# A change to a kernel

A Trainium2 kernel in raw Bass. Each change is traced through the code before it is run; then its result is given, and at the end why.

## The inputs

From the reference program:

~~~python
kernel_name = 'mk_flamingo_gated_d4_seqx_r4_3864b2'
~~~

The reference program's inputs, by name, type and shape:

~~~text
x: float32 [8, 256, 512]
ctx_2048: float32 [8, 256, 512]
g_xattn: float32 [4]
g_ffn: float32 [4]
L0_xattn_w: float32 [512]
L0_xattn_u: float32 [512]
L0_ffn_w_gate_up: float32 [2816, 512]
L0_ffn_w_down: float32 [512, 1408]
L0_ffn_norm_weight: float32 [512]
L1_xattn_Wq: float32 [512, 512]
L1_xattn_Wg: float32 [512, 512]
L1_xattn_bg: float32 [512]
L1_xattn_Wkv: float32 [1024, 512]
L1_xattn_Wo: float32 [512, 512]
L1_ffn_ln_gamma: float32 [512]
L1_ffn_ln_beta: float32 [512]
L1_ffn_spline_bases: float32 [64, 8, 16]
L1_ffn_spline_slopes: float32 [64, 8, 16]
L1_ffn_output_scale: float32 [64]
L2_xattn_time_decay: float32 [512]
L2_xattn_time_first: float32 [512]
L2_ffn_router_w: float32 [8, 512]
L2_ffn_down_w: float32 [8, 16, 512]
L2_ffn_up_w: float32 [8, 512, 16]
L3_xattn_decay: float32 []
L3_xattn_W_in: float32 [512, 512]
L3_xattn_b_in: float32 [512]
L3_xattn_W_out: float32 [512, 512]
L3_xattn_b_out: float32 [512]
L3_xattn_gamma: float32 [512]
L3_xattn_beta: float32 [512]
L3_ffn_Wq: float32 [512, 512]
L3_ffn_keys: float32 [4, 128, 2, 64]
L3_ffn_e_down: float32 [4096, 512]
L3_ffn_e_up: float32 [4096, 512]
~~~

## The kernel

This version passes the check below. Parts that the changes do not touch are left out, as marked.

~~~python
from contextlib import ExitStack
import concourse.bass as bass
from concourse import mybir
ALU = mybir.AluOpType
ACT = mybir.ActivationFunctionType
F32 = mybir.dt.float32
BF16 = mybir.dt.bfloat16
F32R = mybir.dt.float32r
U32 = mybir.dt.uint32
AX = mybir.AxisListType
P = 128
B, T, D = 8, 256, 512
N = B * T
NT = N // P
DC = D // P
TB = T // P
# ... lines 17 to 32 left out
        self.sems, self.before = [], Phase.last
    def sb(self, name, shape, dt=F32):
        return self.ctx.enter_context(self.nc.sbuf_tensor(f"{self.name}_{name}", shape, dt))
# ... lines 36 to 98 left out
def wkv_phase(nc, R, A, name, gate, w_name, u_name, KV=None, rows_dram=None, raw=None, wu=None):
    ph = Phase(nc, name)
    first = KV is not None
    X, ident, tg, stats = R["X"], R["ident"], R["tg"], R["stats"]
    HD = 32
    SHIFT, CAP = 20.0, 62.0
    GT = NT // 4 if first else NT
    NG = NT // GT
    m, var, rstd, w1, w2, nm = (ph.sb(n, [P, NT]) for n in ("m", "var", "rstd", "w1", "w2", "nm"))
    root = w2 if first else ph.sb("root", [P, NT])
    w, u = wu or (ph.sb("w", [P, DC]), ph.sb("u", [P, DC]))
    a, eu, kb, lam, ntg = (ph.sb(n, [P, DC]) for n in ("a", "eu", "kb", "lam", "ntg"))
    V = [ph.sb(f"V{k}", [P, DC, T]) for k in range(3)]
# ... lines 112 to 118 stand in the diff
    wu_in, v_in = ph.sem("wu_in"), [ph.sem(f"v_in{k}") for k in range(3)]
    step, var_ready, lnv_ready, rooted, nm_ready = (ph.sem(n) for n in ("step", "var", "lnv", "rooted", "nm"))
    made, w_min, w_ready, u_ready, edge = (ph.sem(n) for n in ("made", "w_min", "w_ready", "u_ready", "edge"))
    xn_ready, turned, ek_ready, ev_ready, q_ready, p_ready = (ph.sem(n) for n in ("xn", "turned", "ek", "ev", "q", "p"))
    den_ready, s_ready, p0_ready, ln_ready, r_ready = (ph.sem(n) for n in ("den", "s", "p0", "ln", "r"))
    t_ready, m_ready, y_ready, yT_ready, x_ready = (ph.sem(n) for n in ("t", "mr", "y", "yT", "x"))
    own = not first
    if own:
        rowsum, part = ph.sb("rowsum", [P, NT]), ph.sb("part", [P, 1])
        dev = [ph.sb(f"dev{j}", [P, D], BF16) for j in range(TB)]
        part_made, mean_ready, dev_ready = ph.sem("part"), ph.sem("mean"), ph.sem("dev")
# ... lines 130 to 132 left out
    if first:
        g = ph.sb("g", [P, 8])
        W, LT, tio = ph.sb("W", [P, DC, 2 * D]), ph.sb("LT", [P, DC, T]), ph.sb("tio", [P, T])
        E = [ph.sb(f"E{h}", [P, DC, T]) for h in range(2)]
# ... lines 137 to 148 left out
        zeroed, gated, filled, kc_ready, kb_ready, E_ready, EV_ready = (
            ph.sem(n) for n in ("zeroed", "gated", "filled", "kc", "kb_c", "E", "EV"))
# ... lines 151 to 161 left out
    def _(sp):
        ctxT = A["ctxT"].rearrange("(c p) n -> p c n", p=P)
        def load_v(b):
            sp.dma_start(V[b % 3][:, :, :], ctxT[:, :, b * T:(b + 1) * T]).then_inc(v_in[b % 3], 16)
# ... lines 166 to 206 left out
        for b in range(3, B + 3):
# ... lines 208 to 214 left out
            sp.wait_ge(s_ready, b - 2)
# ... lines 216 to 225 left out
    def _(pe):
        ph.tidy(pe)
        def turn(b):
            pe.wait_ge(xn_ready, b + 1)
            if b >= KS:
                pe.wait_ge(kc_ready if first else ek_ready, b + 1 - KS)
            for c in range(DC):
                for j in range(TB):
                    last = pe.transpose(k_ps[b % KS][:, c, j * P:(j + 1) * P], xn[b % 2][:, j, c * P:(c + 1) * P], ident[:, :])
            last.then_inc(turned, 1)
        def turn_back(b):
            pe.wait_ge(y_ready, b + 1)
            for j in range(TB):
                if b and first:
                    pe.wait_ge(x_ready, TB * (b - 1) + j + 1)
# ... lines 241 to 246 left out
                last.then_inc(yT_ready, 1)
        def begin_x(b):
            for j in range(TB):
                if b:
                    pe.wait_ge(x_ready, TB * (b - 1) + j + 1)
                pe.matmul(y_ps[j][:, :, :].rearrange("p c n -> p (c n)"), lhsT=ident[:, :], rhs=X[:, TB * b + j, :],
                          start=True, stop=False)
        def project_k(b, j):
            if j == 0:
                pe.wait_ge(v_in[b % 3], 16 * (b // 3 + 1))
            if b:
                pe.wait_ge(sk_ready, 2 * (b - 1) + j + 1)
            for c in range(DC):
                last = pe.matmul(kp_ps[j][:, :], lhsT=V[b % 3][:, c, j * P:(j + 1) * P], rhs=W[:, c, 0:D],
                                 start=(c == 0), stop=(c == DC - 1))
            last.then_inc(kp_ready, 1)
        def project_v(b, j):
            if 2 * b + j:
                pe.wait_ge(sv_ready, 2 * b + j)
            for c in range(DC):
                last = pe.matmul(vp_ps[:, :], lhsT=V[b % 3][:, c, j * P:(j + 1) * P], rhs=W[:, c, D:2 * D],
# ... lines 268 to 333 left out
    def _(act):
        def roots(k):
            sl = slice(k * GT, (k + 1) * GT)
# ... lines 337 to 340 left out
        def normalise(b):
            if b % (GT // TB) == 0:
                act.wait_ge(nm_ready, b // (GT // TB) + 1)
            if b >= 2:
                act.wait_ge(turned, b - 1)
            for j in range(TB):
                t = TB * b + j
                last = act.activation(xn[b % 2][:, j, :], X[:, t, :], ACT.Identity, bias=nm[:, t:t + 1], scale=rstd[:, t:t + 1])
            last.then_inc(xn_ready, 1)
        def weigh(b):
            h = b % 2
            if b >= 2:
                act.wait_ge(q_ready, b - 1)
                act.wait_ge(ev_ready, b - 1)
                if not first:
                    act.wait_ge(den_ready, b - 1)
            if first:
                act.wait_ge(kb_ready, b + 1)
                act.activation(ek[h][:, :, :], ek[h][:, :, :], ACT.Exp, bias=kb[:, 0:1]).then_inc(ek_ready, 1)
                act.activation(E[h][:, :, :], E[h][:, :, :], ACT.Exp, bias=kb[:, 0:1]).then_inc(E_ready, 1)
            else:
                act.wait_ge(turned, b + 1)
                for c in range(DC):
                    last = act.activation(ek[h][:, c, :], k_ps[b % KS][:, c, :], ACT.Exp, bias=kb[:, c:c + 1])
                last.then_inc(ek_ready, 1)
        def first_column(b):
            act.wait_ge(v_in[b % 3], 16 * (b // 3 + 1))
            if b:
                act.wait_ge(s_ready, b)
# ... lines 370 to 379 stand in the diff
        def keep_x(b):
            for j in range(TB):
                t = TB * b + j
                act.wait_ge(yT_ready, t + 1)
                whole = y_ps[j][:, :, :].rearrange("p c n -> p (c n)")
                if b < B - 1:
                    act.activation(X[:, t, :], whole, ACT.Copy, accum_out=rowsum[:, t:t + 1]).then_inc(x_ready, 1)
                else:
                    act.activation(X[:, t, :], whole, ACT.Copy).then_inc(x_ready, 1)
        def deviate(b):
            act.wait_ge(mean_ready, b + 1)
            for j in range(TB):
                t = TB * b + j
                if b:
                    act.wait_ge(dev_ready, t + 1 - TB)
# ... lines 395 to 420 left out
        def keep(b, k):
            act.wait_ge(S_ready, 2 * b + k + 1)
            for n in range(P // HD):
                d = slice(n * HD, (n + 1) * HD)
# ... lines 425 to 496 left out
    def _(pool):
        if first:
            pool.memset(ident[:, :], 0.0).then_inc(zeroed, 1)
            pool.iota(tio[:, :], pattern=[[1, T]], base=0, channel_multiplier=0, allow_small_or_imprecise_dtypes=True).then_inc(edge, 1)
            pool.wait_ge(zeroed, 1)
            pool.affine_select(out=ident[:, :], in_=ident[:, :], compare_op=ALU.not_equal, fill=1.0, base=0,
                               pattern=[[-1, P]], channel_multiplier=1).then_inc(zeroed, 1)
            pool.memset(R["ones"][:, :], 1.0)
            pool.memset(R["magic"][:, 0:1], MAGIC)
            pool.memset(R["magic"][:, 1:2], -MAGIC)
# ... lines 507 to 520 stand in the diff
            sl = slice(k * GT, (k + 1) * GT)
            if first:
                dve.wait_ge(x_in[k], 16)
                for t in range(k * GT, (k + 1) * GT):
                    last = dve.bn_stats(stats[:, t, :], X[:, t, :])
                last.then_inc(step, 1)
                n += 1
                dve.wait_ge(step, n)
            n = row_chain(dve, stats[:, sl, :], m[:, sl], var[:, sl], w1[:, sl], w2[:, sl], step, n)
            dve.wait_ge(step, n)
            dve.sem_inc(var_ready, 1)
# ... lines 532 to 538 left out
            dve.scalar_tensor_tensor(nm[:, sl], m[:, sl], -1.0, rstd[:, sl], ALU.mult, ALU.mult).then_inc(nm_ready, 1)
            if own:
                dve.memset(stats[:, sl, 5:6], 0.0)
            return n + 3
        def make_keys(b):
            h = b % 2
            dve.wait_ge(turned, b + 1)
            dve.tensor_tensor(ek[h][:, :, :], k_ps[0][:, :, :], LT[:, :, :], ALU.add).then_inc(kc_ready, 1)
            dve.wait_ge(kc_ready, b + 1)
            if b >= 2:
                dve.wait_ge(s_ready, b - 1)
# ... lines 550 to 562 stand in the diff
            for c in range(DC):
# ... lines 564 to 573 stand in the diff
            dve.wait_ge(ev_ready, b + 1)
            if b:
                dve.wait_ge(s_ready, b)
            for c in range(DC):
                last = dve.tensor_tensor_scan(p[:, c, 1:T], a[:, c:c + 1].to_broadcast([P, T - 1]), ev[:, c, 0:T - 1],
                                              0.0, ALU.mult, ALU.add)
# ... lines 580 to 596 stand in the diff
                dve.tensor_tensor(s[:, :, :], E[h][:, :, :], p[:, :, :], ALU.add).then_inc(s_ready, 1)
            else:
                for c in range(DC):
                    last = dve.scalar_tensor_tensor(s[:, c, :], ev[:, c, :], eu[:, c:c + 1], p[:, c, :], ALU.mult, ALU.add)
# ... lines 601 to 609 stand in the diff
            dve.wait_ge(m_ready, b + 1)
            dve.scalar_tensor_tensor(y[:, :, :], den[:, :, :], -2.0, y[:, :, :], ALU.add, ALU.mult).then_inc(y_ready, 1)
        def add_to_x(b):
            for j in range(TB):
                t = TB * b + j
                dve.wait_ge(yT_ready, t + 1)
                dve.scalar_tensor_tensor(X[:, t, :], y_ps[j][:, :, :].rearrange("p c n -> p (c n)"),
                                         ntg[:, 0:1], X[:, t, :], ALU.mult, ALU.add).then_inc(x_ready, 1)
            for j in range(TB):
                t = TB * b + j
                dve.wait_ge(x_ready, t + 1)
# ... lines 621 to 643 left out
            at += 2
            dve.wait_ge(step, at)
            make_keys(0)
        else:
            dve.tensor_scalar(kb[:, :], u[:, :], SHIFT + 19.0, 83.0, ALU.max, ALU.min).then_inc(made, 1)
            dve.wait_ge(made, 1)
            dve.tensor_scalar(kb[:, :], kb[:, :], -1.0, 19.0, ALU.mult, ALU.add).then_inc(u_ready, 1)
            dve.tensor_scalar(u[:, :], u[:, :], 83.0, None, ALU.min).then_inc(u_ready, 1)
            dve.tensor_scalar(turner[:, :], ident[:, :], tg[:, gate:gate + 1], -1.0, ALU.mult, ALU.mult).then_inc(turner_made, 1)
            at = row_group(0, 0)
# ... lines 654 to 660 stand in the diff
            dve.tensor_scalar(ntg[:, 0:1], tg[:, gate:gate + 1], -1.0, None, ALU.mult).then_inc(step, 1)
            at += 1
        for i in range(B):
            if first and 0 < i < B - 1:
                make_keys(i + 1)
            sums(i)
            if first:
                context(i, 0)
            ratio(i)
            if first and i:
                add_to_x(i - 1)
            if first:
# ... lines 673 to 680 stand in the diff
        else:
            for t in range(NT - TB, NT):
                dve.wait_ge(x_ready, t + 1)
                dve.bn_stats(stats[:, t, :], X[:, t, :])
    ph.end()
def ternary_phase(nc, R, A, wgu_q, holes, unit, wgu, wd, sums):
    ph = Phase(nc, "ternary")
    F = A["L0_ffn_w_downT"].shape[0]
    FC = F // P
    tot, scale = ph.sb("tot", [P, 2]), ph.sb("scale", [P, 2])
# ... lines 691 to 700 left out
    def _(pe):
        pe.matmul(s_ps[:, :], lhsT=R["ones"][:, :], rhs=sums[:, :], start=True, stop=True).then_inc(added, 1)
        ph.tidy(pe)
    @block.scalar
    def _(act):
# ... lines 706 to 708 left out
        for n, (w, q, _) in enumerate(parts[own:]):
# ... lines 710 to 712 left out
            elif n:
# ... lines 714 to 716 left out
    def _(dve):
# ... lines 718 to 738 left out
        for n in range(own):
# ... lines 740 to 744 left out
            elif n == 1:
# ... lines 746 to 748 left out
def bitnet_phase(nc, R, A, wgu_q, wd_q, unit, hq, Wh, Wl, Wr, bg, gate):
    ph = Phase(nc, "L0f")
    X, identb, tg, stats, magic = R["X"], R["identb"], R["tg"], R["stats"], R["magic"]
# ... lines 752 to 778 left out
    h_turned, hqT_ready, o_ready, x_ready, st_ready = (ph.pair_sem(n) for n in ("h_turned", "hqT", "o", "x", "st"))
# ... lines 780 to 799 left out
    def _(pe):
# ... lines 801 to 827 left out
        def down(n, h):
            pe.wait_ge(hqT_ready, n + 3)
            pe.wait_ge(x_ready, n + 2)
# ... lines 831 to 895 left out
    def _(pool):
# ... lines 897 to 906 left out
        def one(n, h):
            pool.wait_ge(hk_ready, n + 3)
            pool.wait_ge(h_turned, n + 1)
            pool.tensor_tensor(hq[h][:, :], hid[h][:, :], magic[:, 1:2].to_broadcast([P, F]), ALU.add).then_inc(hq_ready, 1)
# ... lines 911 to 923 left out
    def _(dve):
        count_from_two(dve, xn_ready, am_ready, ac_ready, as_ready, xm_ready, hid_ready, hm_ready, hc_ready, hr_ready, hs_ready, hk_ready, x_ready, st_ready)
# ... lines 926 to 1002 left out
        def out(n, h):
            dve.wait_ge(o_ready, n + 3)
            dve.wait_ge(hs_ready, n + 3)
            dve.scalar_tensor_tensor(X[:, n, :], o_ps[:, :], at(s, n, 7), X[:, n, :], ALU.mult, ALU.add).then_inc(x_ready, 1)
        def measure(n, h):
            dve.wait_ge(x_ready, n + 3)
# ... lines 1009 to 1038 left out
def linear_attention_phase(nc, R, A, KV, Wh, Wl, bg, gate, room):
    ph = Phase(nc, "L1x")
    X, ident, tg, stats = R["X"], R["ident"], R["tg"], R["stats"]
    EPS, HD = 1e-6, 32
    CH = 2 * T
# ... lines 1044 to 1057 left out
    g_ps, d_ps, n_ps = ph.ps("g_ps", [P, CH]), ph.ps("d_ps", [P, 2, T]), ph.ps("n_ps", [P, 2, T])
# ... lines 1059 to 1061 left out
    qp_ready, gp_ready, r_ready, e_ready, q_ready, eg_ready = (ph.sem(n) for n in ("qp", "gp", "r", "e", "q", "eg"))
    nd_ready, dn_ready, dp_ready, rd_ready, ag_ready = (ph.sem(n) for n in ("nd", "dn", "dp", "rd", "ag"))
    agh_ready, agl_ready, o_ready, x_ready = (ph.sem(n) for n in ("agh", "agl", "o", "x"))
    block = ph.start()
    def since(eng, sem, value):
        if value > 0:
            eng.wait_ge(sem, value)
    @block.gpsimd
    def _(pool):
# ... lines 1071 to 1073 left out
        for u in range(NU):
            since(pool, nd_ready, DC * (u - 1))
            for b in range(2):
                g = slice((2 * u + b) * DC, (2 * u + b + 1) * DC)
                for n in range(P // HD):
                    d = slice(n * HD, (n + 1) * HD)
                    pool.tensor_copy(kv[u % 2][d, b, :, 0, d], KV[d, g, 0:HD])
                    last = pool.tensor_copy(kv[u % 2][d, b, :, 1, d], KV[d, g, HD:HD + 1].to_broadcast([HD, DC, HD]))
            last.then_inc(kv_ready, 1)
    @block.tensor
    def _(pe):
# ... lines 1085 to 1098 left out
        def attend(s):
            u, o = s // DC, s % DC
            pe.wait_ge(q_ready, s + 1)
# ... lines 1102 to 1104 left out
            for a, out in ((1, d_ps), (0, n_ps)):
                for b in range(2):
                    last = pe.matmul(out[:, b, :], lhsT=kv[u % 2][:, b, o, a, :], rhs=q[s % 2][:, b * T:(b + 1) * T],
                                     start=True, stop=True)
            last.then_inc(nd_ready, 1)
        def put_out(k):
            u, j = k // UT, k % UT
            pe.wait_ge(agl_ready, DC * (u + 1))
            since(pe, x_ready, k - 1)
# ... lines 1114 to 1120 left out
        for s in range(NS):
            u, o = s // DC, s % DC
            pe.wait_ge(xl_ready, UT * (u + 1))
            since(pe, q_ready, s - 1)
# ... lines 1125 to 1135 left out
    def _(act):
# ... lines 1137 to 1141 left out
        def keys(s):
            act.wait_ge(qp_ready, s + 1)
            since(act, q_ready, s - 1)
            act.activation(e[s % 2][:, :], q_ps[s % 2][:, :], ACT.Relu, scale=-1.0).then_inc(r_ready, 1)
            act.wait_ge(r_ready, s + 1)
# ... lines 1147 to 1151 left out
        def sums(s):
            act.wait_ge(nd_ready, s + 1)
            since(act, ag_ready, s - 1)
            act.activation(dn[s % 2][:, :], d_ps[:, :, :].rearrange("p b t -> p (b t)"), ACT.Identity, bias=eps[:, 0:1]).then_inc(dn_ready, 1)
# ... lines 1156 to 1168 left out
        for s in range(NS):
# ... lines 1170 to 1176 left out
            sums(s)
        high_out(NS - 1)
    @block.vector
    def _(dve):
# ... lines 1181 to 1183 left out
        def low_x(k):
            u, j = k // UT, k % UT
            dve.wait_ge(xh_ready, k + 1)
            c = slice(j * P, (j + 1) * P)
            dve.tensor_tensor(xl[u % 2][:, :, c], t_ps[:, :, :], xh[u % 2][:, :, c].bitcast(F32), ALU.subtract).then_inc(xl_ready, 1)
        def queries(s):
            dve.wait_ge(e_ready, s + 1)
            since(dve, nd_ready, s - 1)
            dve.scalar_tensor_tensor(q[s % 2][:, :], q_ps[s % 2][:, :], 0.0, e[s % 2][:, :], ALU.max, ALU.add).then_inc(q_ready, 1)
# ... lines 1193 to 1207 left out
        def add_to_x(k):
            dve.wait_ge(o_ready, k + 1)
            dve.scalar_tensor_tensor(X[:, k, :], o_ps[k % 2][:, :], tg[:, gate:gate + 1], X[:, k, :], ALU.mult, ALU.add).then_inc(x_ready, 1)
        def measure(k):
            dve.wait_ge(x_ready, k + 1)
# ... lines 1213 to 1265 left out
def spline_phase(nc, R, A, gate, mean, tw, tu):
    ph = Phase(nc, "L1f")
    X, ident, ones, tg, stats = R["X"], R["ident"], R["ones"], R["tg"], R["stats"]
# ... lines 1269 to 1289 left out
    rowsum, dev = ph.sb("rowsum", [P, NT]), [ph.sb(f"dev{h}", [P, D], BF16) for h in range(2)]
    mean_ready, dev_ready = ph.sem("mean"), ph.sem("dev")
# ... lines 1292 to 1301 left out
        ph.sem(n) for n in ("nm", "own", "sigs", "xn", "x_turned", "sgT", "scored"))
# ... lines 1303 to 1307 left out
    put_ready, x_ready, st_ready = ph.sem("put"), ph.pair_sem("x"), ph.pair_sem("st")
    C, Wi, Wo = ph.sb("C", [P, NT, D]), ph.sb("Wi", [P, DC, D]), ph.sb("Wo", [P, DC, D])
    K, rr, rt, wc = ph.sb("K", [P, 2]), ph.sb("rr", [P, T]), ph.sb("rt", [P, T]), ph.sb("wc", [P, TB + 1])
# ... lines 1311 to 1315 left out
        ph.sem(n) for n in ("kept", "wsel", "summed", "copied", "turned", "turned_back", "mixed", "mixed_back", "proj"))
# ... lines 1317 to 1319 left out
    def _(sp):
# ... lines 1321 to 1325 left out
        sp.dma_start(TAB[:, SC:SC + 1], A["L1_ffn_output_scale"].unsqueeze(1)).then_inc(tab_in, 16)
# ... lines 1327 to 1418 left out
    def _(act):
# ... lines 1420 to 1459 left out
        for t in range(NT - 1):
            act.wait_ge(x_ready, t + 3)
            act.activation(stats[:, t, 1:5:3], rowsum[:, t:t + 1].to_broadcast([P, 2]), ACT.Copy, scale=1.0 / D).then_inc(mean_ready, 1)
            act.wait_ge(mean_ready, t + 1)
# ... lines 1464 to 1471 left out
    def _(dve):
        count_from_two(dve, x_ready, st_ready)
# ... lines 1474 to 1500 left out
        dve.tensor_tensor(sigs[:, :, :], own[:, :, :], ss[:, 0, :].unsqueeze(2).to_broadcast([P, DC, NTL]), ALU.mult).then_inc(sigs_ready, 1)
# ... lines 1502 to 1505 left out
        for k in range(2):
            s = slice(k * H, (k + 1) * H)
            dve.wait_ge(scored, 2 * (k + 1))
            link(dve.tensor_reduce(CS[:, s, :], ts_ps[k][:, :, :].rearrange("p t (c a) -> p (t c) a", a=SL), AX.X, ALU.add))
            link(dve.scalar_tensor_tensor(CS[:, s, :], CS[:, s, :], 8.0, cio[:, :].unsqueeze(1).to_broadcast([P, H, NCL]), ALU.mult, ALU.add))
            link(dve.scalar_tensor_tensor(TS[:, s, :], ts_ps[k][:, :, :], 8.0,
                                          tio[:, :, :].rearrange("p a b -> p (a b)").unsqueeze(1).to_broadcast([P, H, NTL]), ALU.mult, ALU.add))
            link(dve.scalar_tensor_tensor(TS[:, s, :].rearrange("p t (c a) -> p (t c) a", a=SL),
                                          CS[:, s, :].rearrange("p t c -> p (t c)").unsqueeze(2).to_broadcast([P, H * NCL, SL]), 256.0,
                                          TS[:, s, :].rearrange("p t (c a) -> p (t c) a", a=SL), ALU.mult, ALU.add))
            link(dve.tensor_reduce(KM[:, s], TS[:, s, :], AX.X, ALU.max))
            dve.tensor_tensor(OH[:, s, :], TS[:, s, :], KM[:, s].unsqueeze(2).to_broadcast([P, H, NTL]), ALU.is_equal).then_inc(oh_made, 1)
            dve.wait_ge(oh_made, k + 1)
            for c in range(k * H // 4, (k + 1) * H // 4):
                ts = slice(4 * c, 4 * c + 4)
                if c > 1:
                    dve.wait_ge(xs_ready, c - 1)
                dve.tensor_tensor(four[c % 2].rearrange("p (t b a) -> p t a b", t=4, b=SL), XN[:, ts, :].rearrange("p t (a b) -> p t a b", b=SL),
                                  OH[:, ts, :].unsqueeze(3).to_broadcast([P, 4, NTL, SL]), ALU.mult).then_inc(xm_made, 1)
                dve.wait_ge(xm_made, c + 1)
                dve.tensor_reduce(XS[:, ts, :], four[c % 2].rearrange("p (t b a) -> p t b a", t=4, b=SL), AX.X, ALU.add).then_inc(xs_ready, 1)
# ... lines 1527 to 1533 left out
        for k in range(2):
            link(dve.tensor_tensor(TS[:, :, :], W1[:, :, :], XM[:, k, :].unsqueeze(2).to_broadcast([P, NT, NTL]), ALU.min))
# ... lines 1536 to 1540 left out
        link(dve.tensor_copy(rt[:, :], ones[:, 0:1].to_broadcast([P, T])))
        link(dve.tensor_tensor_scan(rr[:, :], K[:, 1:2].to_broadcast([P, T]), rt[:, :], 0.0, ALU.mult, ALU.add))
        link(dve.tensor_reduce(wc[:, TB:TB + 1], rr[:, :], AX.X, ALU.add))
        link(dve.tensor_copy(rt[:, :], rr[:, ::-1]))
        for j in range(TB):
            link(dve.tensor_tensor(rr[:, 0:P], rt[:, j * P:(j + 1) * P], ident[:, :], ALU.mult))
            link(dve.tensor_reduce(wc[:, j:j + 1], rr[:, 0:P], AX.X, ALU.add))
        link(dve.tensor_scalar(wc[:, :], wc[:, :], 1.0 / T, None, ALU.mult))
        link(dve.memset(wsel[:, :, :], 0.0))
        dve.wait_ge(b_in, 16)
        link(dve.tensor_scalar(bi[:, :], bi[:, :], wc[:, TB:TB + 1], None, ALU.mult))
        for b in range(B):
            last = dve.tensor_copy(wsel[:, TB * b:TB * (b + 1), b], wc[:, 0:TB])
# ... lines 1554 to 1559 left out
        link(dve.tensor_tensor(U[:, :, :], XS[:, :, :], RNG[:, :, 1:2].to_broadcast([P, NT, SL]), ALU.add))
        link(dve.tensor_tensor(U[:, :, :], U[:, :, :], RG[:, :].unsqueeze(2).to_broadcast([P, NT, SL]), ALU.mult))
# ... lines 1562 to 1567 left out
        link(dve.tensor_tensor(KN[:, :, :], kio[:, :].unsqueeze(1).to_broadcast([P, NT * SL, GR]),
                               GI[:, :, :].rearrange("p t j -> p (t j)").unsqueeze(2).to_broadcast([P, NT * SL, GR]), ALU.is_equal))
# ... lines 1570 to 1576 left out
        link(dve.tensor_tensor(DL[:, :, :], DL[:, :, :], LUT[:, :, SC:SC + 1].to_broadcast([P, NT, SL]), ALU.mult))
# ... lines 1578 to 1581 left out
        for c in range(NT // 4):
            ts = slice(4 * c, 4 * c + 4)
            if c > 1:
                dve.wait_ge(x_ready, 4 * (c - 1) + 2)
            dve.tensor_tensor(four[c % 2].rearrange("p (t a b) -> p t a b", t=4, b=SL), OH[:, ts, :].unsqueeze(3).to_broadcast([P, 4, NTL, SL]),
                              DL[:, ts, :].unsqueeze(2).to_broadcast([P, 4, NTL, SL]), ALU.mult).then_inc(put_ready, 1)
            dve.wait_ge(put_ready, c + 1)
            for t in range(4 * c, 4 * c + 4):
                put = four[c % 2][:, t % 4 * D:(t % 4 + 1) * D]
                if t < NT - 1:
                    dve.scalar_tensor_tensor(X[:, t, :], X[:, t, :], 1.0, put, ALU.mult, ALU.add,
                                             accum_out=rowsum[:, t:t + 1]).then_inc(x_ready, 1)
                else:
                    dve.tensor_tensor(X[:, t, :], X[:, t, :], put, ALU.add).then_inc(x_ready, 1)
        dve.wait_ge(x_ready, NT + 2)
        dve.bn_stats(stats[:, NT - 1, :], X[:, NT - 1, :]).then_inc(st_ready, 1)
    ph.end()
def experts_phase(nc, R, A, gate, late_gate, mean, Wq, Kd, gamma, beta, pr, sel):
    ph = Phase(nc, "L2f")
    X, ident, tg, stats = R["X"], R["ident"], R["tg"], R["stats"]
    E, I = 8, 16
    EI = E * I
# ... lines 1604 to 1606 left out
    W, up = ph.sb("W", [P, DC, EI + E]), ph.sb("up", [P, D])
    H, LG = ph.sb("H", [P, NT, EI]), ph.sb("LG", [P, NT, E])
    MX, WT, FI, K1, MK, RM = ph.sb("MX", [P, NT]), ph.sb("WT", [P, NT, E]), ph.sb("FI", [P, E]), ph.sb("K1", [P, NT, E]), ph.sb("MK", [P, NT, E]), ph.sb("RM", [P, NT, E])
# ... lines 1610 to 1619 left out
    a_ready, a_turned, aT_ready, o_ready, x_ready, st_ready = (ph.pair_sem(n) for n in ("a", "a_turned", "aT", "o", "x", "st"))
    v_in, Kd_zero, route_in, sel_made = (ph.sem(n) for n in ("v_in", "Kd_zero", "route_in", "sel_made"))
    block = ph.start()
    @block.sync
    def _(sp):
        sp.dma_start(W[:, :, 0:EI], A["L2_ffn_downT"].rearrange("(c p) n -> p c n", p=P)).then_inc(w_in, 16)
        sp.dma_start(W[:, :, EI:EI + E], A["L2_ffn_routerT"].rearrange("(c p) n -> p c n", p=P)).then_inc(w_in, 16)
        sp.dma_start(up[:, :], A["L2_ffn_up"]).then_inc(w_in, 16)
        sp.dma_start(bo[:, :], A["L3_xattn_b_out"].partition_broadcast(B)).then_inc(v_in, 16)
        sp.dma_start(gamma[:, :], A["L3_xattn_gamma"].partition_broadcast(P)).then_inc(v_in, 16)
        sp.dma_start(beta[:, :], A["L3_xattn_beta"].partition_broadcast(P)).then_inc(v_in, 16)
# ... lines 1631 to 1637 left out
    def _(pool):
        pool.iota(FI[:, :], pattern=[[-1, E]], base=E, channel_multiplier=0, allow_small_or_imprecise_dtypes=True).then_inc(iota_made, 1)
# ... lines 1640 to 1646 left out
    def _(pe):
# ... lines 1648 to 1669 left out
        def up_again(i):
            for h in range(2):
                pe.wait_ge(aT_ready, here(i, h))
                pe.wait_ge(x_ready, before(i, h))
# ... lines 1674 to 1686 left out
    def _(act):
# ... lines 1688 to 1695 left out
        def keep_hidden(i, h):
            act.wait_ge(h_ready, here(i, h))
            act.activation(H[:, 2 * i + h, :], h_ps[h][:, 0:EI], ACT.Silu).then_inc(H_ready, 1)
            act.activation(LG[:, 2 * i + h, :], h_ps[h][:, EI:EI + E], ACT.Copy).then_inc(LG_ready, 1)
# ... lines 1700 to 1715 left out
    def _(dve):
# ... lines 1717 to 1729 left out
        dve.wait_ge(v_in, 48)
# ... lines 1731 to 1737 left out
        dve.tensor_tensor(LG[:, :, :], LG[:, :, :], MX[:, :].unsqueeze(2).to_broadcast([P, NT, E]), ALU.subtract).then_inc(ex_asked, 1)
# ... lines 1739 to 1765 left out
        def add_to_x(i):
            for h in range(2):
                t = 2 * i + h
                dve.wait_ge(o_ready, here(i, h))
                dve.scalar_tensor_tensor(X[:, t, :], o_ps[h][:, :], tg[:, gate:gate + 1], X[:, t, :], ALU.mult, ALU.add).then_inc(x_ready, 1)
            for h in range(2):
                t = 2 * i + h
                dve.wait_ge(x_ready, here(i, h))
# ... lines 1774 to 1780 left out
def decay_phase(nc, R, gamma, beta, pr, sel, Wq, Kd, queries, sims, row):
    ph = Phase(nc, "L3x")
    X, stats = R["X"], R["stats"]
    HT, EARLY, HD, AT = NT // 2, 4, 4, NT - 3
    ident = R["ident"]
    m, var, rstd, root, w1, w2, mid, nmid, sq, rowsum = (
        ph.sb(n, [P, NT]) for n in ("m", "var", "rstd", "root", "w1", "w2", "mid", "nmid", "sq", "rowsum"))
    eps, part = ph.sb("eps", [P, 1]), ph.sb("part", [P, 1])
# ... lines 1789 to 1796 left out
    step, asked, rooted, eps_made, spread, part_made = (ph.sem(n) for n in ("step", "asked", "rooted", "eps_made", "spread", "part"))
    hroot_ready, row_ready, xn_ready, turned, xT_ready, q_ready, qT_ready, s_ready, sims_ready = (
        ph.sem(n) for n in ("hroot", "row", "xn", "turned", "xT", "q", "qT", "s", "sims"))
    mid_ready, y_ready, sq_ready, root_ready, z_ready, xb_ready, x_ready, mean_ready, st_ready = (
        ph.sem(n) for n in ("mid", "y", "sq", "root", "z", "xb", "x", "mean", "st"))
    block = ph.start()
    @block.gpsimd
    def _(pool):
        pool.memset(eps[:, :], LN_EPS).then_inc(eps_made, 1)
        pool.memset(part[:, :], 1.0 / D).then_inc(part_made, 1)
        for t in range(NT):
            pool.wait_ge(y_ready, t + 1)
            pool.tensor_tensor(X[:, t, :], X[:, t, :], beta[:, :], ALU.add).then_inc(xb_ready, 1)
        pool.wait_ge(part_made, 1)
        for t in range(AT):
            pool.wait_ge(x_ready, t + 1)
            pool.tensor_tensor(stats[:, t, 1:5:3], rowsum[:, t:t + 1].to_broadcast([P, 2]), part[:, 0:1].to_broadcast([P, 2]),
                               ALU.mult).then_inc(mean_ready, 1)
    @block.tensor
    def _(pe):
# ... lines 1817 to 1819 left out
        pe.wait_ge(y_ready, NT)
# ... lines 1821 to 1825 left out
        for h in range(2):
# ... lines 1827 to 1832 left out
            last.then_inc(q_ready, 1)
        for h in range(2):
# ... lines 1835 to 1837 left out
            last.then_inc(s_ready, 1)
    @block.scalar
    def _(act):
# ... lines 1841 to 1843 left out
        for g in range(2):
            for t in range(HT * g, HT * (g + 1)):
                act.wait_ge(y_ready, t + 1)
# ... lines 1847 to 1852 left out
            ts = slice(HT * g, HT * (g + 1))
            act.wait_ge(sq_ready, HT * (g + 1))
            act.activation(root[:, ts], sq[:, ts], ACT.Sqrt, scale=1.0 / D, bias=eps[:, 0:1]).then_inc(root_ready, 1)
        def square_x(t):
            act.wait_ge(mean_ready, t + 1)
# ... lines 1858 to 1869 left out
        def copy_query(h):
            act.wait_ge(q_ready, h + 1)
# ... lines 1872 to 1888 left out
        act.wait_ge(s_ready, 1)
        act.activation(sims[:, 0, :, :], s_ps[0], ACT.Copy).then_inc(sims_ready, 1)
    @block.vector
    def _(dve):
# ... lines 1893 to 1900 left out
        def make_y(t):
            if t % TB == 0:
                dve.wait_ge(spread, t // TB + 1)
            dve.scalar_tensor_tensor(Y[:, t, :], X[:, t, :], rstd[:, t:t + 1], bank[:, t // TB, :], ALU.mult, ALU.add).then_inc(y_ready, 1)
        def scale_y(g, n):
            ts = slice(HT * g, HT * (g + 1))
            dve.wait_ge(sq_ready, HT * (g + 1))
            dve.tensor_scalar(var[:, ts], sq[:, ts], 1.0 / D, LN_EPS, ALU.mult, ALU.add).then_inc(step, 1)
            dve.wait_ge(root_ready, g + 1)
            dve.reciprocal(w2[:, ts], root[:, ts]).then_inc(step, 1)
            dve.wait_ge(step, n + 2)
            dve.tensor_tensor(w1[:, ts], w2[:, ts], w2[:, ts], ALU.mult).then_inc(step, 1)
            dve.wait_ge(step, n + 3)
            dve.tensor_tensor(w1[:, ts], w1[:, ts], var[:, ts], ALU.mult).then_inc(step, 1)
            dve.wait_ge(step, n + 4)
            dve.tensor_scalar(w1[:, ts], w1[:, ts], -0.5, 1.5, ALU.mult, ALU.add).then_inc(step, 1)
            dve.wait_ge(step, n + 5)
            dve.tensor_tensor(w2[:, ts], w2[:, ts], w1[:, ts], ALU.mult).then_inc(step, 1)
            dve.wait_ge(step, n + 6)
            return n + 6
        def add_to_x(i):
            for h in range(2):
                t = 2 * i + h
                if i:
                    dve.wait_ge(x_ready, t - 1)
                dve.scalar_tensor_tensor(z[h][:, :], Y[:, t, :], mid[:, t:t + 1], gamma[:, :], ALU.subtract, ALU.mult).then_inc(z_ready, 1)
            for h in range(2):
# ... lines 1928 to 1930 left out
                if t < AT:
                    dve.scalar_tensor_tensor(X[:, t, :], z[h][:, :], w2[:, t:t + 1], X[:, t, :], ALU.mult, ALU.add,
                                             accum_out=rowsum[:, t:t + 1]).then_inc(x_ready, 1)
                else:
                    dve.scalar_tensor_tensor(X[:, t, :], z[h][:, :], w2[:, t:t + 1], X[:, t, :], ALU.mult, ALU.add).then_inc(x_ready, 1)
# ... lines 1936 to 1966 left out
        dve.wait_ge(x_ready, NT)
        for t in range(AT, NT):
            dve.bn_stats(stats[:, t, :], X[:, t, :])
        dve.wait_ge(s_ready, 2)
        dve.tensor_copy(sims[:, 1, :, :], s_ps[1]).then_inc(sims_ready, 1)
    ph.end()
def route_phase(nc, R, A, name, xT_dram, first, second, idx, wts, stat, gate, Wq, Kd, xT, sims, row):
    ph = Phase(nc, name)
    X, ident, stats = R["X"], R["ident"], R["stats"]
    NP = NT // 2
    HD, NK, KB = 4, 128, 8
# ... lines 1978 to 1989 left out
    sums, pk = two("sums", [P, HD, KB, KB]), two("pk", [P, HD, KB], U32)
    I, FW, PK = ph.sb("I", [P, 2, 2, S]), ph.sb("FW", [P, NT, S]), ph.sb("PK", [P, NT, S])
# ... lines 1992 to 2001 left out
    xn_ready, turned, xT_ready, q_ready, qT_ready, s_ready, sims_ready = (ph.pair_sem(n) for n in ("xn", "turned", "xT", "q", "qT", "s", "sims"))
    best_ready, at_ready, sums_ready, fin_ready, pk_ready, kept = (ph.pair_sem(n) for n in ("best", "at", "sums", "fin", "pk", "kept"))
# ... lines 2004 to 2012 left out
    def _(pool):
# ... lines 2014 to 2018 left out
        with pool.Fori(0, NP) as i:
            pool.wait_ge(kept, both(i))
            for k in range(3):
                pool.tensor_tensor(rank[:, 0, :, :], rank[:, 0 if k else 1, :, :],
                                   near[:, k:k + 1].unsqueeze(2).to_broadcast([P, 2, S]), ALU.add).then_inc(found, 1)
# ... lines 2024 to 2032 left out
    def _(pe):
        for s in (turned, q_ready, s_ready):
            pe.sem_inc(s, 4)
        def pair(i, *regroup):
# ... lines 2037 to 2042 left out
            for h in range(2):
# ... lines 2044 to 2051 left out
                last.then_inc(q_ready, 1)
            for h in range(2):
# ... lines 2054 to 2057 left out
                last.then_inc(s_ready, 1)
# ... lines 2059 to 2064 left out
    def _(act):
# ... lines 2066 to 2073 left out
        def pair(i, more):
# ... lines 2075 to 2081 left out
            for h in range(2):
                act.wait_ge(q_ready, here(i, h))
                act.wait_ge(s_ready, before(i, h))
                act.activation(qT[h][:, :, :], q_ps[h][:, :, :], ACT.Copy).then_inc(qT_ready, 1)
            for h in range(2):
                act.wait_ge(s_ready, here(i, h))
# ... lines 2088 to 2103 left out
    def _(dve):
# ... lines 2105 to 2112 left out
        def mask(j):
            dve.tensor_tensor(M2[:, j, :, :], rank[:, j, :, :].rearrange("p t s -> p (t s)").unsqueeze(2).to_broadcast([P, 2 * S, KB]),
                              kio[:, j, :].unsqueeze(1).to_broadcast([P, 2 * S, KB]), ALU.is_equal).then_inc(masked, 1)
# ... lines 2116 to 2119 left out
        def choose(i, masks):
# ... lines 2121 to 2130 left out
            for h in range(2):
                dve.wait_ge(best_ready, here(i, h))
                bh = best[h][:, :, :].rearrange("p (n two) k -> p n two k", two=2)
                dve.tensor_tensor(sums[h][:, :, :, :], bh[:, :, 0, :].unsqueeze(3).to_broadcast([P, HD, KB, KB]),
                                  bh[:, :, 1, :].unsqueeze(2).to_broadcast([P, HD, KB, KB]), ALU.add).then_inc(sums_ready, 1)
# ... lines 2136 to 2185 left out
def retrieve_phase(nc, R, A, name, xT_dram, rows_dram, first, second, idx, wts, stat, gate, out):
    ph = Phase(nc, name)
# ... lines 2188 to 2230 left out
    summed, y_ready, stored, out_last = ph.sem("summed"), ph.sem("y"), ph.sem("stored"), ph.sem("out_last")
# ... lines 2232 to 2240 left out
    def _(sp):
# ... lines 2242 to 2256 left out
        for a in range(begun[-1], TG):
            sp.wait_ge(y_ready, a + 1)
# ... lines 2259 to 2261 left out
    def _(pool):
# ... lines 2263 to 2274 left out
        for q in range(NQ):
            for k in range(NP):
# ... lines 2277 to 2279 left out
                if k == 2 and q:
                    pool.wait_ge(y_ready, begun[q])
# ... lines 2282 to 2293 left out
    def _(pe):
# ... lines 2295 to 2304 left out
        def begin(q):
            if q:
                pe.wait_ge(y_ready, begun[q])
# ... lines 2308 to 2318 left out
        def add_up(n, h, q, closing=False):
            pe.wait_ge(eul_ready, n + 3)
            pe.wait_ge(atl_ready, n + 3)
            for a in range(tiles[q]):
                for w, x in ((ath, euh), (ath, eul), (atl, euh)):
                    last = pe.matmul(o_ps[a][:, :], lhsT=w[h][:, a * P:(a + 1) * P], rhs=x[h][:, :], start=False, stop=False)
                if closing:
                    pe.matmul(o_ps[a][:, :], lhsT=zero[:, :], rhs=zero[:, 0:1].to_broadcast([P, D]), start=False, stop=True).then_inc(summed, 1)
# ... lines 2327 to 2441 left out
    def _(dve):
# ... lines 2443 to 2533 left out
        for q in range(NQ):
# ... lines 2535 to 2537 left out
            for a in range(tiles[q]):
                dve.wait_ge(summed, begun[q] + a + 1)
                dve.scalar_tensor_tensor(X[:, begun[q] + a, :], o_ps[a][:, :], tg[:, gate:gate + 1], X[:, begun[q] + a, :],
                                         ALU.mult, ALU.add).then_inc(y_ready, 1)
    ph.end()
def build(nc, A, out):
    with ExitStack() as ctx:
        def sb(name, shape, dt=F32):
            return ctx.enter_context(nc.sbuf_tensor(name, shape, dt))
# ... lines 2547 to 2550 left out
        xT = nc.dram_tensor("xT", (3, P, DC, D), F32, kind="Internal").ap()
        with nc.sbuf_tensor("X", [P, NT, D], F32) as X:
            R["X"] = X
            with nc.sbuf_tensor("KV", [P, B * DC, 33], F32) as KV, nc.sbuf_tensor("wgu", [P, DC, 2 * F], F32) as wgu, \
                    nc.sbuf_tensor("sums", [P, 35], F32) as sums, nc.sbuf_tensor("unit", [P, 3], F32) as unit:
# ... lines 2556 to 2558 left out
                with nc.sbuf_tensor("wd", [P, F // P, D], F32) as wd:
                    wkv_phase(nc, R, A, "L0x", 0, "L0_xattn_w", "L0_xattn_u", KV, raw=(wgu, wd, sums))
                    ternary_phase(nc, R, A, wgu_q, holes, unit, wgu, wd, sums)
                with nc.sbuf_tensor("Wh", [P, 3 * DC, D], F32R) as Wh, nc.sbuf_tensor("Wl", [P, 3 * DC, D], F32R) as Wl, \
                        nc.sbuf_tensor("bg", [P, DC], F32) as bg:
                    with nc.sbuf_tensor("Wr", [P, 3 * DC, D], F32) as Wr:
# ... lines 2565 to 2567 left out
            mean, first, second = (late.enter_context(nc.sbuf_tensor(n, s, d)) for n, s, d in (
# ... lines 2569 to 2571 left out
            with nc.sbuf_tensor("tw", [P, DC], F32) as tw, nc.sbuf_tensor("tu", [P, DC], F32) as tu:
                spline_phase(nc, R, A, 5, mean, tw, tu)
                wkv_phase(nc, R, A, "L2x", 2, "L2_xattn_time_decay", "L2_xattn_time_first", rows_dram=rows, wu=(tw, tu))
            with nc.sbuf_tensor("Wq", [P, DC, D], F32) as Wq, nc.sbuf_tensor("Kd", [P, 4, 2 * P], F32) as Kd:
                with nc.sbuf_tensor("gamma", [P, D], F32) as gamma, nc.sbuf_tensor("beta", [P, D], F32) as beta, \
                        nc.sbuf_tensor("pr", [B, D], F32) as pr, nc.sbuf_tensor("sel", [B, B, P], F32) as sel:
                    experts_phase(nc, R, A, 6, 3, mean, Wq, Kd, gamma, beta, pr, sel)
                    with nc.sbuf_tensor("queries", [P, DC, N], F32) as queries, nc.sbuf_tensor("sims", [P, 2, 8, P], F32) as sims, \
                            nc.sbuf_tensor("row", [P, 3, NT], F32) as row:
# ... lines 2581 to 2625 left out
~~~

## The check

Each version is built for the chip and then run in the instruction-level simulator with its race detector on. The run must end, and the outputs must be finite and agree with the reference within bounds. A version can fail by a data race, a semaphore race, a deadlock, NaN or inf, wrong values, a read of memory that it has not written, or a refusal by the build. The simulator fills memory that was never written with NaN and refuses most reads of bytes that still belong to an earlier tile.

## Change 1, to the kernel above

~~~diff
--- before.py
+++ after.py
@@ -112,7 +112,7 @@
     xn = [ph.sb(f"xn{h}", [P, TB, D]) for h in range(2)]
     ek = [ph.sb(f"ek{h}", [P, DC, T]) for h in range(2)]
     ev, p, q, den, s, r = (ph.sb(n, [P, DC, T]) for n in ("ev", "p", "q", "den", "s", "r"))
-    y = r if first else ph.sb("y", [P, DC, T])
+    y = s if first else ph.sb("y", [P, DC, T])
     KS = 1 if first else 2
     k_ps = [ph.ps(f"k_ps{h}", [P, DC, T]) for h in range(KS)]
     y_ps = [ph.ps(f"y_ps{j}", [P, DC, P]) for j in range(TB)]
@@ -370,10 +370,9 @@
             act.activation(p[:, :, 0:1], V[b % 3][:, :, 0:1], ACT.Copy).then_inc(p0_ready, 1)
         def invert(b):
             act.wait_ge(den_ready, b + 1)
-            if b and first:
-                act.wait_ge(yT_ready, TB * b)
-            elif b:
+            if b:
                 act.wait_ge(m_ready, b)
+                act.wait_ge(t_ready, b)
             act.activation(r[:, :, :], den[:, :, :], ACT.Ln).then_inc(ln_ready, 1)
             act.wait_ge(ln_ready, b + 1)
             act.activation(r[:, :, :], r[:, :, :], ACT.Exp, scale=-1.0).then_inc(r_ready, 1)
@@ -507,14 +506,42 @@
             for h in range(2):
                 for j in range(2):
                     pool.memset(sv[h][j][:, :, :, HD:HD + 1], 1.0).then_inc(filled, 1)
+        def value(b):
+            pool.wait_ge(ek_ready, b + 1)
+            pool.wait_ge(v_in[b % 3], 16 * (b // 3 + 1))
+            if b:
+                pool.wait_ge(p_ready, b)
+                if not first:
+                    pool.wait_ge(s_ready, b)
+            pool.tensor_tensor(ev[:, :, :], ek[b % 2][:, :, :], V[b % 3][:, :, :], ALU.mult).then_inc(ev_ready, 1)
+        def own_value(b):
+            pool.wait_ge(den_ready, b + 1)
+            pool.wait_ge(E_ready, b + 1)
+            pool.tensor_tensor(E[b % 2][:, :, :], E[b % 2][:, :, :], V[b % 3][:, :, :], ALU.mult).then_inc(EV_ready, 1)
+        def correct(b):
+            pool.wait_ge(r_ready, b + 1)
+            pool.tensor_tensor(den[:, :, :], den[:, :, :], r[:, :, :], ALU.mult).then_inc(t_ready, 1)
+        def mean_rows(b):
+            pool.wait_ge(x_ready, TB * (b + 1))
+            ts = slice(TB * b, TB * (b + 1))
+            pool.tensor_tensor(stats[:, ts, 1:5:3], rowsum[:, ts].unsqueeze(2).to_broadcast([P, TB, 2]),
+                               part[:, 0:1].unsqueeze(2).to_broadcast([P, TB, 2]), ALU.mult).then_inc(mean_ready, 1)
         if own:
             pool.memset(part[:, :], 1.0 / D).then_inc(part_made, 1)
             pool.wait_ge(part_made, 1)
-            for b in range(B if first else B - 1):
-                pool.wait_ge(x_ready, TB * (b + 1))
-                ts = slice(TB * b, TB * (b + 1))
-                pool.tensor_tensor(stats[:, ts, 1:5:3], rowsum[:, ts].unsqueeze(2).to_broadcast([P, TB, 2]),
-                                   part[:, 0:1].unsqueeze(2).to_broadcast([P, TB, 2]), ALU.mult).then_inc(mean_ready, 1)
+        value(0)
+        for i in range(B):
+            if first:
+                own_value(i)
+                if i + 1 < B:
+                    value(i + 1)
+                correct(i)
+            else:
+                if i:
+                    mean_rows(i - 1)
+                correct(i)
+                if i + 1 < B:
+                    value(i + 1)
     @block.vector
     def _(dve):
         def row_group(k, n):
@@ -550,13 +577,6 @@
             for c in range(DC):
                 last = dve.tensor_scalar(E[h][:, c, :], ek[h][:, c, :], u[:, c:c + 1], CAP, ALU.add, ALU.min)
             last.then_inc(kb_ready, 1)
-        def value(b):
-            dve.wait_ge(ek_ready, b + 1)
-            dve.wait_ge(v_in[b % 3], 16 * (b // 3 + 1))
-            if b:
-                dve.wait_ge(s_ready, b)
-                dve.wait_ge(p_ready, b)
-            dve.tensor_tensor(ev[:, :, :], ek[b % 2][:, :, :], V[b % 3][:, :, :], ALU.mult).then_inc(ev_ready, 1)
         def sums(b):
             if b:
                 dve.wait_ge(den_ready, b)
@@ -564,10 +584,13 @@
                 last = dve.tensor_tensor_scan(q[:, c, 1:T], a[:, c:c + 1].to_broadcast([P, T - 1]), ek[b % 2][:, c, 0:T - 1],
                                               0.0, ALU.mult, ALU.add)
             last.then_inc(q_ready, 1)
-            if not first:
-                dve.wait_ge(q_ready, b + 1)
-                if b:
-                    dve.wait_ge(y_ready, b)
+            dve.wait_ge(q_ready, b + 1)
+            if b:
+                dve.wait_ge(y_ready, b)
+            if first:
+                dve.wait_ge(E_ready, b + 1)
+                dve.tensor_tensor(den[:, :, :], E[b % 2][:, :, :], q[:, :, :], ALU.add).then_inc(den_ready, 1)
+            else:
                 for c in range(DC):
                     last = dve.scalar_tensor_tensor(den[:, c, :], ek[b % 2][:, c, :], eu[:, c:c + 1], q[:, c, :], ALU.mult, ALU.add)
                 last.then_inc(den_ready, 1)
@@ -580,17 +603,11 @@
             last.then_inc(p_ready, 1)
         def ratio(b):
             h = b % 2
-            if first:
-                dve.wait_ge(q_ready, b + 1)
-                if b:
-                    dve.wait_ge(y_ready, b)
-                dve.wait_ge(E_ready, b + 1)
-                dve.tensor_tensor(den[:, :, :], E[h][:, :, :], q[:, :, :], ALU.add).then_inc(den_ready, 1)
-                dve.wait_ge(den_ready, b + 1)
-                dve.tensor_tensor(E[h][:, :, :], E[h][:, :, :], V[b % 3][:, :, :], ALU.mult).then_inc(EV_ready, 1)
             dve.wait_ge(p_ready, b + 1)
             dve.wait_ge(p0_ready, b + 1)
-            if b:
+            if b and first:
+                dve.wait_ge(yT_ready, TB * b)
+            elif b:
                 dve.wait_ge(m_ready, b)
             if first:
                 dve.wait_ge(EV_ready, b + 1)
@@ -601,9 +618,8 @@
                 last.then_inc(s_ready, 1)
         def invert(b):
             dve.wait_ge(r_ready, b + 1)
-            dve.tensor_tensor(den[:, :, :], den[:, :, :], r[:, :, :], ALU.mult).then_inc(t_ready, 1)
             dve.wait_ge(s_ready, b + 1)
-            if b:
+            if b and not first:
                 dve.wait_ge(yT_ready, TB * b)
             dve.tensor_tensor(y[:, :, :], s[:, :, :], r[:, :, :], ALU.mult).then_inc(m_ready, 1)
             dve.wait_ge(t_ready, b + 1)
@@ -654,7 +670,6 @@
         if first:
             make_keys(1)
         dve.wait_ge(w_ready, 1 if first else 2)
-        value(0)
         if first:
             at = row_group(1, at)
             dve.wait_ge(gated, 1)
@@ -673,8 +688,6 @@
                 if 1 < i + 1 < NG:
                     at = row_group(i + 1, at)
                 context(i, 1)
-            if i + 1 < B:
-                value(i + 1)
             invert(i)
         if first:
             add_to_x(B - 1)
~~~

### Trace

1. Hunks in order.
 - `y = s if first`: the alias moves from `r` to `s`, with no change in size.
 - ACT `invert`: its wait becomes `m_ready` b plus `t_ready` b in both variants.
 - Pool gains `value` (writes ev, reads ek and V), `own_value` (E in place, reads V), `correct` (den in place, reads r) and `mean_rows`, plus a loop that drives them.
 - DVE loses `value`, with its waits on `ek_ready`, `v_in`, `s_ready` and `p_ready`.
 - DVE `sums`: the first variant's den addition moves in from `ratio`, with waits on `q_ready`, `y_ready` and `E_ready`.
 - DVE `ratio`: den and E*V leave; `yT_ready` TB*b is waited on in the first variant, `m_ready` b otherwise.
 - DVE `invert`: the den*r product leaves, and the `yT_ready` wait stays only for not first.
 - The calls `value(0)` and `value(i + 1)` leave the DVE body.

2. Alias y = s, first variant. For b=0, `ratio` writes s (`s_ready` 1). `invert` then waits `r_ready` 1 and `s_ready` 1 and writes y=s*r in place (`m_ready` 1). It waits `t_ready` 1 and `m_ready` 1 and writes y again (`y_ready` 1). PE `turn_back(0)` reads y. For b=1, does `ratio(1)` overwrite s under PE? `dve.wait_ge(yT_ready, TB * b)` asks for 2, which are both turn-backs of b=0. The p scan's `s_ready` b wait still protects p. The overwrite is ordered.

3. Could that earlier `yT_ready` wait hang? `turn_back(b-1)` needs `y_ready` b and `x_ready` up to TB*(b-2)+j+1. Those come from `invert(b-1)` and `add_to_x(b-2)`, both issued in DVE trip b-1, before `ratio(b)`. The printed waits form no cycle. The PE body's own order is left out.

4. r. ACT overwrites r at b after `m_ready` b (the DVE product has read it) and `t_ready` b (Pool has read it). At b=1 these are 1 and 1, and at b=7 they are 7 and 7. PE no longer reads r in the first variant, because y is s. Every printed reader is covered.

5. den. `correct(b)` waits `r_ready` b+1, which follows `ln_ready` b+1, so ACT's Ln read is over. DVE reads den after `t_ready` b+1. The next den write, in `sums(b+1)`, waits `y_ready` b+1. In the first variant q is also guarded, by `den_ready` b at the top of `sums`. These accesses are ordered.

6. E and V in the first variant. `own_value(b)` waits `den_ready` b+1 (DVE has read E) and `E_ready` b+1. Its V has landed, because Pool's earlier `value(b)` waited `v_in`. DVE reads E after `EV_ready` b+1. `make_keys(b)` rewrites E[h] after `s_ready` b-1, which is the addition of b-2. `load_v` of b waits `s_ready` b-2, which lies behind `EV_ready` and `ev_ready` of b-3. V is safe.

7. ev. The writer `value(b)` waits `p_ready` b, and in the second variant also `s_ready` b, since there s reads ev. The DVE scan waits `ev_ready` b+1. The old contents are protected and the new ones are awaited.

8. Pool operands: all are fp32 in SBUF, with no PSUM operand. Each of `value`, `own_value` and `correct` works on the same partitions in and out, so no core reads what another core wrote. That is legal, since the Trainium skill's GPSIMD engine reference only bars PSUM and warns about cross-core reads.

9. Pool order. In the first variant: value(0), own_value(0), value(1), correct(0), own_value(1), and so on. `value(1)` needs `ek_ready` 2 and `p_ready` 1, and both can arrive before `r_ready` 1, just as the old DVE order placed value(1) before invert(0). In the second variant: value(0), correct(0), value(1), mean_rows(0), correct(1), ..., mean_rows(6), correct(7). That gives means for b=0..6, equal to the old B-1 trips. `mean_rows(i-1)` needs only `keep_x(i-1)`, which follows `y_ready` i. ACT's body order is left out, and the printed waits force no cycle.

10. Waits that went with DVE `value`. Its `v_in` wait served V reads that DVE no longer makes. Its `ek_ready` b+1 wait also stood ahead of the next `sums(b)`, whose first instruction is `dve.tensor_tensor_scan(q[:, c, 1:T], ..., ek[b % 2][:, c, 0:T - 1], ...)`. What orders that ek read now? `sums` begins with `if b: dve.wait_ge(den_ready, b)`, then `for c in range(DC):`, then the scan. The old numbering leaves no hidden line between them: 550 to 562 end at the `den_ready` wait, 563 is the `for`, and 564 is the scan. The waits on `q_ready`, `E_ready` and `ev_ready` all come after the scan.

11. First variant, b=0. DVE writes ek[0] in `make_keys(0)`, and ACT then rewrites it in place: `act.activation(ek[h]..., ek[h]..., ACT.Exp, ...).then_inc(ek_ready, 1)`. DVE goes on through `make_keys(1)` (`turned` 2), `w_ready` 1, `row_group(1, at)` and `gated` 1 to the scan. None of these names `ek_ready`. Whether `rooted` from ACT happens to come after `weigh(0)` lies in lines left out. For b>=1, `t_ready` b lies behind Pool's `value(b)`, which waited `ek_ready` b+1, so those trips are ordered.

12. Second variant, b=0 (L2x). `row_group(0, 0)` ends by incrementing `nm_ready`. Only after that can ACT `normalise(0)`, PE `turn(0)` and ACT `weigh(0)` write ek[0]. DVE meanwhile passes `dve.wait_ge(w_ready, 1 if first else 2)` and enters `sums(0)` directly, since `value(0)` is gone. `w_ready` belongs to the weight preparation; its producer is not printed, but nothing printed ties it to `ek_ready` 1. So the scan can read ek[0] while or before ACT writes it.

13. Second variant, b=1. Pool runs `correct(0)` before `value(1)`, so `t_ready` 1 says nothing about `ek_ready` 2. `y_ready` is DVE's own. Only an ACT order of weigh(1) before invert(0) would help, through `r_ready`, and that order is unseen. The b=0 case does not depend on it.

14. Ranking. The aliasing, r, den, E, V and ev all have printed closing lines. The unawaited ek read in `sums` does not: the scan on DVE and the Exp on ACT touch the same bytes with no semaphore between them. By the printed lines it is exposed at b=0 in the first phase, and again at b=0 in L2x, where the tile may also be unwritten or stale and NaN or wrong numbers could follow. With the race detector on, the forecast is a data race on ek as the first failure.

Verdict before the run: it fails with a data race (chance of passing: 5 in 100).

### Result

The version read memory that it had not written, or went out of bounds.

~~~text
RuntimeError: Attempt to read data for sbuf tensor L2x_ek0 (id: 191) accessed memory that's potentially conflicting with
  - L1f_XN (line 35, 
~~~

## Trying a fix

Steps 10 and 12 found it. `L2x_ek0` (id 191) is `ek[0]` of the second variant: at b=0 the q scan can read it before `weigh(0)` writes it, while its bytes still carry `L1f_XN`, the spline phase's tile. The message is cut after "line 35,".

~~~diff
--- before.py
+++ after.py
@@ -579,4 +579,5 @@
             last.then_inc(kb_ready, 1)
         def sums(b):
+            dve.wait_ge(ek_ready, b + 1)
             if b:
                 dve.wait_ge(den_ready, b)
~~~

Every q scan now follows the Exp that fills its `ek`, in both variants, and the later den read is covered too. The wait is the one DVE `value(b)` held, now after `invert(b - 1)`. `weigh(b)` needs only keys and older counts, so no cycle shows. ACT's and PE's body orders are left out, so a hang or a race hidden by the first fault, for instance around the earlier `yT_ready` wait, remains the risk. Chance of passing: 84 in 100.

The patched version passed the check.

The pass confirms that the missing wait was the fault and that the earlier `yT_ready` wait brings no hang in the simulator; the patched version was not run on a chip. The patch cures the fault and gives up no part of the change. In the first variant for b>=1 the added wait repeats an order that `t_ready` b already gave. The forecast's "no cycle shows" rested partly on left-out body orders.

## Why change 1 failed

Engines order their accesses to SBUF against each other through semaphores, and a wait holds back only the engine that makes it; another engine needs a wait of its own, for example on the same semaphore or on something that comes after that wait. The Trainium skill's architecture overview says that the engines run in parallel and synchronise only so. The refusal of bytes that belong to an earlier tile is the checker's rule, stated with the check. Before the change, DVE's own `value(b)` held the wait ahead of `sums(b)`. A chip could be harmed too: the scan can take old XN data into q and den (not run).

The trace in hindsight. Steps 10 and 12 reached the cause; step 14 chose the wrong class. It put a data race first, without working out which event comes first, although step 12 already listed the chain. In L2x the only writer of ek[0] needs `nm_ready`, then a normalise, the transposes and `weigh(0)`, while the printed lines leave DVE only the `w_ready` wait before its scan. The likely first complaint was therefore a refused read.

Step 14 also called the first phase exposed at b=0. The failing run's message names no fault in `L0x`. There ek[0] is already written by `make_keys(0)`, so the read is not of foreign bytes; whether left-out lines order the Exp is not shown. Step 8 overstated the GPSIMD page, which has more cautions than the two it named. The patched version keeps the Pool move and the alias, so the closings of steps 2 to 9 agree with its pass.

To carry over. When a block moves to another engine, list its waits and find each later instruction on the old engine that leaned on them. If the unguarded read is a buffer's first use in its phase, expect a read of stale or unwritten bytes before a race report.
